# A change to a kernel

A Trainium2 kernel in raw Bass. Each change is traced through the code before it is run; then its result is given, and at the end why.

## The inputs

The reference program's inputs, by name, type and shape:

~~~text
x: float32 [128, 768]
src: int32 [2176]
dst: int32 [2176]
edge_attr_256: float32 [2176, 256]
L0_gnn_Wn: float32 [768, 768]
L0_gnn_bn: float32 [768]
L0_gnn_We: float32 [768, 256]
L0_gnn_be: float32 [768]
L0_gnn_W1: float32 [3, 768, 1536]
L0_gnn_b1: float32 [3, 768]
L0_gnn_ln_g: float32 [3, 768]
L0_gnn_ln_b: float32 [3, 768]
L0_gnn_W2: float32 [3, 768, 768]
L0_gnn_b2: float32 [3, 768]
L0_gnn_Wqkv: float32 [2304, 768]
L0_gnn_bqkv: float32 [2304]
L0_gnn_Wo: float32 [768, 768]
L0_gnn_bo: float32 [768]
L1_gnn_W: float32 [64, 64]
L1_gnn_attn_l: float32 [1, 12, 64]
L1_gnn_attn_r: float32 [1, 12, 64]
L1_gnn_W_res: float32 [64, 64]
L2_gnn_W1: float32 [768, 768]
L2_gnn_att_src1: float32 [768]
L2_gnn_att_dst1: float32 [768]
L2_gnn_b1: float32 [768]
L2_gnn_W2: float32 [768, 768]
L2_gnn_att_src2: float32 [768]
L2_gnn_att_dst2: float32 [768]
L2_gnn_b2: float32 [768]
L3_gnn_W1: float32 [768, 1024]
L3_gnn_a_src1: float32 [4, 256]
L3_gnn_a_dst1: float32 [4, 256]
L3_gnn_b1: float32 [1024]
L3_gnn_g1: float32 [1024]
L3_gnn_be1: float32 [1024]
L3_gnn_Wr1: float32 [768, 1024]
L3_gnn_br1: float32 [1024]
L3_gnn_W2: float32 [1024, 768]
L3_gnn_a_src2: float32 [1, 768]
L3_gnn_a_dst2: float32 [1, 768]
L3_gnn_b2: float32 [768]
L3_gnn_g2: float32 [768]
L3_gnn_be2: float32 [768]
L3_gnn_Wr2: float32 [1024, 768]
L3_gnn_br2: float32 [768]
~~~

## The kernel

This version passes the check below. Parts that the changes do not touch are left out, as marked.

~~~python
import concourse.bass as bass
from concourse import mybir
from contextlib import ExitStack
F32 = mybir.dt.float32
BF16 = mybir.dt.bfloat16
F32R = mybir.dt.float32r
I32 = mybir.dt.int32
ALU = mybir.AluOpType
ACT = mybir.ActivationFunctionType
AX = mybir.AxisListType
P = 128
D = 768
DE = 256
E = 2176
EC = E // P
KC = D // P
HALF = D // 2
HC = 3
LAYERS = 3
H0, DH = 8, 96
H1, O1 = 12, 64
H3, O3 = 4, 256
D3 = H3 * O3
K3 = D3 // P
SLOPE = 0.2
EPS = 1e-5
MASKED = -1e30
UNIT = 1536
REGION = 9
RING = 2 * REGION
U_WN, U_WE, U_LAYER, U_Q, U_K, U_V, U_WO, U_C1, U_C2 = 0, 3, 9, 36, 39, 42, 45, 48, 51
U_G1, U_R1, U_G2, U_R2, U_END = 54, 58, 62, 66, 70
PRELUDE = 4
VECTOR_LOW = [0, 1, 2, 4, 5, 7, 8]
POOL_LOW = [3, 6]
EDGE_CUTS = [0, EC // 2, EC]
def place(u):
    if u < PRELUDE:
        return (RING - PRELUDE + u) * UNIT
    return (0 if u < U_Q else u // REGION % 2) * REGION * UNIT + u % REGION * UNIT
LATE = [*range(U_V, U_V + 3), *range(U_WO, U_WO + 3), *range(U_G1, U_R1), *range(U_G2, U_END)]
def high_place(u):
    if U_V <= u < U_V + 3:
        return (u - U_V) * UNIT
    if U_WO <= u < U_WO + 3:
        return (3 + u - U_WO) * UNIT
    if U_G1 <= u < U_R1:
        return (REGION + u - U_G1) * UNIT
    if U_G2 <= u < U_END:
        return (u - U_G2) * UNIT
    return (REGION + u % REGION) * UNIT
def unit_index(u):
    return u if u < PRELUDE else u - (REGION - PRELUDE)
ROWS = [
    [("bn", D)] + [("b1", LAYERS * D), ("b2", LAYERS * D)] + [("bo", D), ("c2b", D)],
    [("bqkv", 3 * D), ("g1b", D3), ("g2b", D), ("r2b", D), ("ln2b", D)],
]
ROW_BASE = [0, 32]
ROW_LEN = [sum(n for _, n in g) for g in ROWS]
ROW_COLS = [n // P for n in ROW_LEN]
ROW_AT = {}
for _g, _rows in enumerate(ROWS):
    _at = 0
    for _name, _n in _rows:
        ROW_AT[_name] = (_g, _at)
        _at += _n
COL_BE, COL_C1B, COL_G1G, COL_G1B, COL_LNG = 0, KC, 2 * KC, 2 * KC + K3, 2 * KC + 2 * K3
COL_LNB = COL_LNG + LAYERS * KC
COL_R1B = COL_LNB + LAYERS * KC
COLS = COL_R1B + K3
ATT_AT = {"c1": (0, 2 * D), "c2": (2 * D, 2 * D), "g1": (4 * D, 2 * D3), "g2": (4 * D + 2 * D3, 2 * D)}
CONV = {"c1": 0, "c2": 1, "g1": 2, "g2": 3}
W_START, W_WEIGHTS, W_HOTS, W_NORM, W_PROB, W_BLOCK, W_COPY, W_B1 = 8, 12, 8, 10, 4, 12, 2, 6
DST = 32
TERMS = {"c1": 1, "c2": 2}
GAIN2_AT = 6 * D + 2 * D3
def gnn_kernel(nc, x_in, src_in, dst_in, edge_in, stream_in, cols_in, rows_in, blk_in, blka_in, att_in, out):
    ctx = ExitStack()
    with ctx:
        def sb(name, shape, dt=F32):
            return ctx.enter_context(nc.sbuf_tensor(name, shape, dt))
        sems = {}
        def sem(name):
            if name not in sems:
                sems[name] = ctx.enter_context(nc.semaphore(name))
            return sems[name]
        def sb_under(name, shape, parts):
            with nc.sbuf_tensor(name, shape, F32) as whole:
                pass
            return whole, [sb(*p) for p in parts]
        ring, (lows_r, highs_r) = sb_under("ring", [P, RING * UNIT], [("lows", [P, REGION * UNIT], F32R),
                                                                      ("highs", [P, REGION * UNIT], F32R)])
        def rounded(at, n):
            if at < REGION * UNIT:
                return lows_r[:, at:at + n]
            return highs_r[:, at - REGION * UNIT:at - REGION * UNIT + n]
        row3 = sb("row3", [P, max(ROW_LEN)], BF16)
        ones3 = sb("ones3", [P, P], BF16)
# ... lines 99 to 119 left out
        hidT = sb("hidT", [P, K3, P])
        norm = sb("norm", [P, D3])
        edge_sum = norm[:, 0:DE]
        edge_sumT = norm[:, DE:2 * DE].rearrange("p (k n) -> p k n", k=2)
        h_nat = sb("h_nat", [P, D3])
        pair = sb("pair", [P, 2, D])
# ... lines 126 to 138 left out
        RG = 2 * H1 * P + 4 * D + 4 * H0 * P - D
        with nc.sbuf_tensor("edge_parts", [P, EC * (2 * P + DE)], F32R) as edge_parts:
# ... lines 141 to 143 left out
        deep_high, deep_low = (act_parts[:, i * D3:(i + 1) * D3].rearrange("p (k n) -> p k n", k=K3) for i in (1, 2))
        assert 3 * D3 <= 4 * D
        agg_high, agg_low, hid_high, hid_low, act_high, act_low = (
            act_parts[:, i * D:(i + 1) * D].rearrange("p (k n) -> p k n", k=KC) for i in range(6))
        def part(at, n):
            return region[:, at:at + n]
# ... lines 150 to 153 left out
        features_low = lows_r[:, E0:E0 + EC * DE].rearrange("p (k n) -> p k n", k=EC)
        assert EC * DE <= 3 * UNIT
        TAIL = EC * (2 * P + DE)
        rows_f, rows_r = part(TAIL, sum(ROW_COLS)), part(TAIL + sum(ROW_COLS), sum(ROW_COLS))
        colf, maskf = part(TAIL + 2 * sum(ROW_COLS), P), part(TAIL + 2 * sum(ROW_COLS) + P, 2 * P)
        assert TAIL + 2 * sum(ROW_COLS) + 3 * P <= RG
        junk = [nodes[:, 0:HALF], nodes[:, HALF:D]]
        w_l = part(0, H1 * P).rearrange("p (h n) -> p h n", h=H1)
        w_r = part(H1 * P, H1 * P).rearrange("p (h n) -> p h n", h=H1)
        A0 = 2 * H1 * P
        q_nat, k_nat, v_nat = (part(A0 + i * D, D) for i in range(3))
        qT, kT, prob, probT = (part(A0 + 3 * D + i * H0 * P, H0 * P).rearrange("p (h n) -> p h n", h=H0)
                               for i in range(4))
        e12 = part(A0, H1 * P).rearrange("p (h n) -> p h n", h=H1)
# ... lines 168 to 172 left out
        gain2 = part(V0 + 2 * D3 + 2 * D, D)
        assert V0 + 2 * D3 + 3 * D <= RG - 6 * D + D3
        watt = {n: sb("watt_" + n, [P, KC, DST + 1]) for n in ("c1", "c2")}
        pair_l = sb("pair_l", [DST + 1, P])
        pair_r = sb("pair_r", [DST + 1, P])
        wpart = sb("wpart", [P, 2, 2, KC])
        bank = [ctx.enter_context(nc.psum_tensor(f"bank{i}", [P, 512], F32)) for i in range(8)]
        A, T, G = bank[0:4], bank[4:6], bank[6:8]
        NB = [G[0], G[1], A[0], A[1]]
        scratch = nc.dram_tensor("row_parts", [3, sum(ROW_LEN)], BF16).ap()
        block = ctx.enter_context(nc.Block())
        @block.sync
        def _(sp):
            def load(row, at, j):
                sp.dma_start(ring[:, at:at + UNIT],
                             stream_in[bass.ds(row, 1), :, :].rearrange("o p n -> (o p) n")
                             ).then_inc(sem(f"weights{j}_in"), 16)
            def load_edges(i):
                k = slice(EDGE_CUTS[i], EDGE_CUTS[i + 1])
                sp.dma_start(features[:, k, :], edge_in[:, k, :]).then_inc(sem(f"edges{i}_in"), 16)
            def load_vectors(name):
                at, n = ATT_AT[name]
                sp.dma_start(att[name], att_in[:, at:at + n].partition_broadcast(P)).then_inc(sem(name + "_att_in"), 16)
# ... lines 196 to 220 left out
            for j in range(REGION):
                if j < PRELUDE:
                    sp.wait_ge(sem(f"weights{j}_in"), 16)
                if j == REGION - 3:
                    sp.wait_ge(sem("edge_sums"), 1)
                load(PRELUDE + j, j * UNIT, j)
            load_vectors("c1")
            def layer_read(l, j):
                sp.wait_ge(sem("hidden_proj" if j < 6 else "update_proj"),
                           2 * l + 1 + (j // 3 if j < 6 else int(j > 6)))
                sp.nop(nofuse=True)
                sp.wait_ge(sem(f"weights{j}_in"), 16 * l + (32 if j < PRELUDE else 16))
                sp.nop(nofuse=True)
            with sp.Fori(0, LAYERS - 1) as l:
# ... lines 235 to 237 left out
            def follow(u):
                j = u % REGION
                sp.wait_ge(sem(f"weights{j}_in"), 16 * (u // REGION - (0 if j < PRELUDE else 1)))
                load(unit_index(u), place(u), j)
            for u in range(U_Q, U_V):
                layer_read(LAYERS - 1, u % REGION)
                load(unit_index(u), place(u), u % REGION)
            load_vectors("c2")
            for u in range(U_C1, U_C2):
                sp.wait_ge(sem(f"weights{u % REGION}_in"), 16 * (U_Q // REGION + (1 if u % REGION < PRELUDE else 0)))
                load(unit_index(u), place(u), u % REGION)
            for u in range(U_V, U_V + 3):
                layer_read(LAYERS - 1, u % REGION)
                load(unit_index(u), place(u), u % REGION)
            for u in range(U_C2, U_C2 + 3):
                follow(u)
            sp.wait_ge(sem("q_proj"), 2)
            for u in range(U_WO, U_WO + 3):
                follow(u)
            sp.wait_ge(sem("v_proj"), 2)
            for u in (*range(U_G1, U_G1 + 3), *range(U_G1 + 6, U_G1 + REGION)):
                follow(u)
            sp.wait_ge(sem("out_proj"), 2)
            for u in range(U_G1 + 3, U_G1 + 6):
                follow(u)
            sp.wait_ge(sem("b1_agg"), 2)
            load_vectors("g1")
            load_vectors("g2")
            sp.dma_start(gain2, att_in[:, GAIN2_AT:GAIN2_AT + D].partition_broadcast(P)).then_inc(sem("gain2_in"), 16)
            sp.wait_ge(sem("c1_proj"), 2)
            sp.wait_ge(sem("c1_watt"), 1)
            for u in range(U_R2 + 1, U_R2 + 3):
                follow(u)
            sp.wait_ge(sem("c2_proj"), 1)
            sp.wait_ge(sem("c2_watt"), 1)
            follow(U_R2 + 3)
            sp.wait_ge(sem("g1_proj"), 2)
            for u in range(U_G1 + REGION, U_R2 + 1):
                follow(u)
            for i in range(2):
                sp.wait_ge(sem("out_ready"), i + 1)
                sp.dma_start(out[:, i * HALF:(i + 1) * HALF], norm[:, i * HALF:(i + 1) * HALF]
                             ).then_inc(sem("out_stored"), 16)
            sp.wait_ge(sem("out_stored"), 32)
        @block.gpsimd
        def _(pool):
            pool.memset(warm[:, :], 0.0).then_inc(sem("warm"), 1)
            pool.iota(iota_i[:, 0:P], [[1, P]], base=0, channel_multiplier=-1).then_inc(sem("iotas"), 1)
            pool.iota(iota_i[:, P:2 * P], [[1, P]], base=0, channel_multiplier=0).then_inc(sem("iotas"), 1)
            pool.memset(onesf[:, :], 1.0).then_inc(sem("constants"), 1)
            pool.memset(ones3[:, :], 1.0).then_inc(sem("constants"), 1)
            pool.memset(mhalf[:, :], -0.5).then_inc(sem("mhalf"), 1)
            pool.memset(bd[:, :], 0.0).then_inc(sem("bd_zero"), 1)
            pool.wait_ge(sem("mhalf"), 1)
            for n in ("c1", "c2"):
                pool.memset(watt[n][:, :, :], 0.0).then_inc(sem("rows_zero"), 1)
            for i, t in enumerate((pair_l, pair_r)):
                pool.memset(t[:, :], 0.0).then_inc(sem("rows_zero"), 1)
# ... lines 296 to 299 left out
            def low_parts(l):
                for i, j in enumerate(POOL_LOW):
                    pool.wait_ge(sem("weight_high"), REGION * l + (j + 1))
                    pool.nop(nofuse=True)
                    u = slice(j * UNIT, (j + 1) * UNIT)
                    pool.tensor_tensor(lows_r[:, u], ring[:, u], highs_r[:, u].bitcast(F32), ALU.subtract
                                       ).then_inc(sem("weight_low_pool"), 1)
                    pool.wait_ge(sem("weight_low_pool"), len(POOL_LOW) * l + (i + 1))
                    pool.nop(nofuse=True)
            low_parts(0)
            def reciprocal_deviation(n):
                pool.wait_ge(sem("ln_var"), n + 1)
                pool.tensor_tensor(rstd[:, :], veps[:, :], mhalf[:, :], ALU.pow).then_inc(sem("ln_rstd"), 1)
# ... lines 313 to 330 left out
            def late_low(u):
                n = LATE.index(u)
                pool.wait_ge(sem("late_high"), n + 1)
                pool.tensor_tensor(rounded(place(u), UNIT), ring[:, place(u):place(u) + UNIT],
                                   rounded(high_place(u), UNIT).bitcast(F32), ALU.subtract
                                   ).then_inc(sem("late_low"), 1)
                pool.wait_ge(sem("late_low"), n + 1)
            for u in range(U_V, U_V + 3):
                late_low(u)
            for u in range(U_WO, U_WO + 3):
                late_low(u)
            reciprocal_deviation(LAYERS)
# ... lines 343 to 352 left out
            reciprocal_deviation(LAYERS + 5)
        @block.tensor
        def _(pe):
            def keep_warm(bank_, n):
                for _ in range(n):
                    pe.matmul(bank_[:, :], warm[:, 0:P], warm[:, :], start=True, stop=True)
            def arrived(u, j):
                pe.wait_ge(sem(f"weights{j}_in"), 16 * (u // REGION + (1 if j < PRELUDE else 0)))
            def add_row(dst, name, at, n, start=False, stop=True):
                g, off = ROW_AT[name]
                b = ROW_BASE[g]
                return pe.matmul(dst[:, 0:n], ones3[b:b + 3, :], row3[b:b + 3, bass.ds(at + off, n)],
                                 start=start, stop=stop)
            def products(u0, bank_, lhsT, chunks, half, w, ks, ready=None, stop=False):
                for k in ks:
                    b = (half * chunks + k) * w
                    u = u0 + b // UNIT
                    if b % UNIT == 0 or k == ks[0]:
                        arrived(u, u % REGION)
                    if ready is not None:
                        ready(k)
                    o = place(u) + b % UNIT
                    mm = pe.matmul(bank_[:, 0:w], lhsT[:, k, :], ring[:, o:o + w],
                                   start=(k == 0), stop=(stop and k == chunks - 1))
                return mm
            def project(u0, banks, lhsT, chunks, done, row=None, at=0, more=None, w=HALF, ready=None):
                for half in range(2):
                    mm = products(u0, banks[half], lhsT, chunks, half, w, range(chunks),
                                  ready if half == 0 else None, stop=row is None)
                    if row is not None:
                        mm = add_row(banks[half], row, at + half * w, w)
                    mm.then_inc(sem(done), 1)
                    if more is not None:
                        more(half)
            def layer_unit(l, j):
                if j in POOL_LOW:
                    pe.wait_ge(sem("weight_low_pool"), len(POOL_LOW) * l + (POOL_LOW.index(j) + 1))
                else:
                    pe.wait_ge(sem("weight_low"), len(VECTOR_LOW) * l + (VECTOR_LOW.index(j) + 1))
# ... lines 392 to 404 left out
                                pe.wait_ge(sem("late_low"), LATE.index(u) + 1)
# ... lines 406 to 413 left out
            def late_project(u0, banks, parts_, done, row, at, ready=None, more=None):
                for half in range(2):
                    late_products(u0, banks[half], parts_, KC, half, HALF, ready=ready if half == 0 else None)
                    add_row(banks[half], row, at + half * HALF, HALF).then_inc(sem(done), 1)
                    if more is not None:
                        more(half)
            def halves_of_actT(n):
                def ready(k):
                    if k % HC == 0:
                        pe.wait_ge(sem("actT"), n + k // HC)
                return ready
            def transposes(src, banks, done, per=HC, n=KC):
                for c in range(n):
                    mm = pe.transpose(banks[c // per][:, (c % per) * P:(c % per + 1) * P],
                                      src[:, c * P:(c + 1) * P], ident[:, :])
                    if c % per == per - 1:
                        mm.then_inc(sem(done), 1)
            def edge_sums(i, low=False):
                for k in range(EDGE_CUTS[i], EDGE_CUTS[i + 1]):
                    o, moving = (P, features_low) if low else (0, src_edge)
                    mm = pe.matmul(G[0][:, o:P + DE], dst_hot[:, k, :], moving[:, k, :],
                                   start=(k == 0 and not low), stop=True, skip_group_check=True)
                return mm
            pe.wait_ge(sem("warm"), 1)
            keep_warm(A[3], W_START)
            pe.wait_ge(sem("x_in"), 16)
            pe.wait_ge(sem("ident"), 1)
            transposes(x, T, "actT_psum")
            keep_warm(A[3], W_WEIGHTS)
            products(U_WN, A[0], actT, KC, 0, HALF, range(4), halves_of_actT(1))
            keep_warm(A[3], W_HOTS)
            for i in range(2):
                pe.wait_ge(sem("one_hots"), 2)
                pe.wait_ge(sem("features_high"), i + 1)
                edge_sums(i)
            for i in range(2):
                pe.wait_ge(sem("features_low"), i + 1)
                mm = edge_sums(i, low=True)
            mm.then_inc(sem("edge_sums"), 1)
            products(U_WN, A[0], actT, KC, 0, HALF, range(4, KC))
            pe.wait_ge(sem("constants"), 2)
            pe.wait_ge(sem("rows_ready"), 32)
            add_row(A[0], "bn", 0, HALF).then_inc(sem("node_proj"), 1)
            pe.wait_ge(sem("cnt"), 1)
            pe.transpose(T[0][:, 0:P], cnt[:, :], ident[:, :]).then_inc(sem("graph_T"), 1)
            pe.wait_ge(sem("edge_sum"), 1)
            pe.transpose(T[1][:, 0:P], edge_sum[:, 0:P], ident[:, :])
            pe.transpose(T[1][:, P:2 * P], edge_sum[:, P:2 * P], ident[:, :]).then_inc(sem("graph_T"), 1)
            products(U_WN, A[1], actT, KC, 1, HALF, range(KC))
            add_row(A[1], "bn", HALF, HALF).then_inc(sem("node_proj"), 1)
            pe.wait_ge(sem("cntT"), 1)
            pe.wait_ge(sem("nodes"), 1)
            pe.matmul(A[0][:, 0:P], onesf[:, :], cntT[:, :], start=True, stop=True).then_inc(sem("deg_rows"), 1)
            pe.wait_ge(sem("edge_sumT"), 1)
            arrived(U_WE, U_WE)
            for c in range(KC):
                for k in range(2):
                    o = place(U_WE) + k * D + c * P
                    mm = pe.matmul(A[2 + c // HC][:, (c % HC) * P:(c % HC + 1) * P], ring[:, o:o + P],
                                   edge_sumT[:, k, :], start=(k == 0), stop=(k == 1))
# ... lines 474 to 481 left out
            def split_products(l, bank_, b0, xs, bias, done):
                for k, (high, _, ready, _) in enumerate(xs):
                    b = b0 + k * HALF
                    ready()
                    if b % UNIT == 0 or k == 0:
                        layer_unit(l, b // UNIT)
                    pe.matmul(bank_[:, 0:HALF], high, highs_r[:, b:b + HALF],
                              start=(k == 0), stop=False)
                    pe.matmul(bank_[:, 0:HALF], high, lows_r[:, b:b + HALF],
                              start=False, stop=False)
                for k, (_, low, _, ready) in enumerate(xs):
                    b = b0 + k * HALF
                    ready()
                    pe.matmul(bank_[:, 0:HALF], low, highs_r[:, b:b + HALF],
                              start=False, stop=False)
                add_row(bank_, *bias).then_inc(sem(done), 1)
            def after(*waits):
                def ready():
                    for name, value in waits:
                        pe.wait_ge(sem(name), value)
                return ready
            def layer(l):
                for half in range(2):
                    pe.wait_ge(sem("nodes"), 2 * l + (half + 1))
                    for c in range(HC):
                        cc = half * HC + c
                        mm = pe.transpose(T[half][:, c * P:(c + 1) * P], nodes[:, cc * P:(cc + 1) * P], ident[:, :])
                    mm.then_inc(sem("actT_psum"), 1)
                    for c in range(HC):
                        cc = half * HC + c
                        mm = pe.matmul(G[half][:, c * P:(c + 1) * P], nodes[:, cc * P:(cc + 1) * P], mixT[:, :],
                                       start=True, stop=True)
                    mm.then_inc(sem("agg_psum"), 1)
                xs = [(act_high[:, k, :], act_low[:, k, :],
                       after(*([("act_high", 2 * l + (1 + k // HC))] if k % HC == 0 else [])),
                       after(*([("act_low", 2 * l + (1 + k // HC))] if k % HC == 0 else []))) for k in range(KC)]
                xs += [(agg_high[:, k, :], agg_low[:, k, :],
                        after(*([("agg_high", 2 * l + (1 + k // HC))] if k % HC == 0 else [])),
                        after(*([("agg_low", 2 * l + (1 + k // HC))] if k % HC == 0 else []))) for k in range(KC)]
                for half in range(2):
                    split_products(l, A[half], half * 2 * KC * HALF, xs, ("b1", l * D + half * HALF, HALF),
                                   "hidden_proj")
                keep_warm(A[2], W_NORM)
                for c in range(KC):
                    if c < 2:
                        pe.wait_ge(sem("hidden_norm_a"), 2 * l + (c + 1))
                    if c == HC:
                        pe.wait_ge(sem("hidden_norm_b"), l + 1)
                    pe.transpose(T[c // HC][:, (c % HC) * P:(c % HC + 1) * P], norm[:, c * P:(c + 1) * P],
                                 ident[:, :]).then_inc(sem("hidT_psum"), 1)
                xs = [(hid_high[:, k, :], hid_low[:, k, :],
                       after(("hid_high_a", HC * l + (k + 1)) if k < HC else ("hid_high_b", l + 1)),
                       after(("hid_low", 2 * l + (1 + k // HC)))) for k in range(KC)]
                for half in range(2):
                    split_products(l, A[2 + half], (2 * 2 * KC + half * KC) * HALF, xs,
                                   ("b2", l * D + half * HALF, HALF), "update_proj")
            with pe.Fori(0, LAYERS) as l:
                layer(l)
            for half in range(2):
                pe.wait_ge(sem("nodes"), 2 * LAYERS + half + 1)
                for c in range(HC):
                    cc = half * HC + c
                    mm = pe.transpose(T[half][:, c * P:(c + 1) * P], nodes[:, cc * P:(cc + 1) * P], ident[:, :])
                mm.then_inc(sem("actT_psum"), 1)
            late_project(U_Q, A[0:2], (act_high, act_low), "q_proj", "bqkv", 0,
                         lambda which, k: pe.wait_ge(sem("act_" + which), 2 * LAYERS + k // HC + 1)
                         if k % HC == 0 else None)
            project(U_K, A[2:4], actT, KC, "k_proj", "bqkv", D, ready=halves_of_actT(3))
            def head_transposes(src, banks, done):
                for h in range(H0):
                    mm = pe.transpose(banks[h // 4][0:DH, (h % 4) * P:(h % 4 + 1) * P],
                                      src[:, h * DH:(h + 1) * DH], ident[:, :])
                    if h % 4 == 3:
                        mm.then_inc(sem(done), 1)
            def between(half):
                if half == 0:
                    pe.wait_ge(sem("q_nat"), 2)
                    head_transposes(q_nat, T, "qT_psum")
                    pe.wait_ge(sem("k_nat"), 2)
                    head_transposes(k_nat, A[0:2], "kT_psum")
            late_project(U_V, G, (act_high, act_low), "v_proj", "bqkv", 2 * D, more=between)
            for b in range(2):
                pe.wait_ge(sem("qT"), b + 1)
                pe.wait_ge(sem("kT"), b + 1)
                for h in range(4 * b, 4 * b + 4):
                    mm = pe.matmul(A[2 + b][:, (h % 4) * P:(h % 4 + 1) * P], qT[0:DH, h, :], kT[0:DH, h, :],
                                   start=True, stop=True)
                mm.then_inc(sem("scores"), 1)
            pe.wait_ge(sem("v_nat"), 2)
            for b in range(2):
                keep_warm(G[0], W_PROB)
                pe.wait_ge(sem("prob"), b + 1)
                for h in range(4 * b, 4 * b + 4):
                    mm = pe.transpose(T[b][:, (h % 4) * P:(h % 4 + 1) * P], prob[:, h, :], ident[:, :])
                mm.then_inc(sem("probT_psum"), 1)
            for b in range(2):
                pe.wait_ge(sem("probT"), b + 1)
                for h in range(4 * b, 4 * b + 4):
                    mm = pe.matmul(A[b][:, (h % 4) * DH:(h % 4 + 1) * DH], probT[:, h, :],
                                   v_nat[:, h * DH:(h + 1) * DH], start=True, stop=True)
                mm.then_inc(sem("attn_psum"), 1)
            for half in range(2):
                pe.wait_ge(sem("attended"), half + 1)
                for c in range(HC):
                    cc = half * HC + c
                    mm = pe.transpose(G[half][:, c * P:(c + 1) * P], norm[:, cc * P:(cc + 1) * P], ident[:, :])
                mm.then_inc(sem("attnT_psum"), 1)
            late_project(U_WO, A[2:4], (hid_high, hid_low), "out_proj", "bo", 0,
                         lambda which, k: pe.wait_ge(sem("attnT_" + which), k // HC + 1) if k % HC == 0 else None)
            def x_transposes(n):
                keep_warm(G[0], W_BLOCK)
                for half in range(2):
                    pe.wait_ge(sem("x_ready"), 2 * n + half + 1)
                    for c in range(HC):
                        cc = half * HC + c
                        mm = pe.transpose(T[half][:, c * P:(c + 1) * P], x[:, cc * P:(cc + 1) * P], ident[:, :])
                    mm.then_inc(sem("actT_psum"), 1)
                keep_warm(G[0], W_COPY)
            x_transposes(0)
            pe.wait_ge(sem("actT"), 6)
            pe.wait_ge(sem("bd"), 4)
            pe.wait_ge(sem("masks"), 2)
            pe.wait_ge(sem("w_lr"), 4)
            EB = [G[0], G[1], T[0]]
            for b in range(3):
                pe.matmul(EB[b][:, :], identb[:, :], mask1[:, :, :].rearrange("p h n -> p (h n)"),
                          start=True, stop=True)
                for h in range(4 * b, 4 * b + 4):
                    o = EB[b][:, (h % 4) * P:(h % 4 + 1) * P]
                    pe.matmul(o, w_l[:, h, :], actT[:, h // 2, :], start=False, stop=True, skip_group_check=True)
                    mm = pe.matmul(o, actT[:, h // 2, :], w_r[:, h, :], start=False, stop=True,
                                   skip_group_check=True)
                mm.then_inc(sem("b1_logits"), 1)
            for c in range(KC):
                mm = pe.matmul(A[c // HC][:, (c % HC) * P:(c % HC + 1) * P], actT[:, c, :], bd[:, 0:P],
                               start=True, stop=True)
                if c % HC == HC - 1:
                    mm.then_inc(sem("ft_psum"), 1)
            for c in range(KC):
                pe.matmul(A[2 + c // HC][:, (c % HC) * P:(c % HC + 1) * P], actT[:, c, :], bd[:, P:2 * P],
                          start=(c % HC == 0), stop=True, skip_group_check=True)
            keep_warm(T[1], W_B1)
            pe.wait_ge(sem("ft"), 2)
            AB = [A[0], A[1], T[1]]
            for b in range(3):
                if b > 0:
                    keep_warm(T[1] if b == 1 else G[0], W_B1)
                pe.wait_ge(sem("b1_alpha"), b + 1)
                for h in range(4 * b, 4 * b + 4):
                    mm = pe.transpose(AB[b][:, (h % 4) * P:(h % 4 + 1) * P], e12[:, h, :], ident[:, :])
                mm.then_inc(sem("b1_alphaT_psum"), 1)
            for h in range(H1):
                if h % 4 == 0:
                    pe.wait_ge(sem("b1_alphaT"), h // 4 + 1)
                mm = pe.matmul(A[2 + h // 6][:, (h % 6) * O1:(h % 6 + 1) * O1], alphaT12[:, h, :],
                               h_nat[:, h * O1:(h + 1) * O1], start=False, stop=True, skip_group_check=True)
                if h % 6 == 5:
                    mm.then_inc(sem("b1_agg"), 1)
            def terms(lhsT, name, ready=None):
                pe.wait_ge(sem(name + "_watt"), 1)
                for k in range(KC):
                    if ready is not None:
                        ready(k)
                    mm = pe.matmul(G[1][0:DST + 1, 0:P], watt[name][:, k, :], lhsT[:, k, :],
                                   start=(k == 0), stop=(k == KC - 1))
                mm.then_inc(sem("conv_terms"), 1)
            def logits(eb, heads, name):
                pe.matmul(eb[:, 0:heads * P], identb[:, :], mask2[:, 0:heads, :].rearrange("p h n -> p (h n)"),
                          start=True, stop=False)
                pe.wait_ge(sem("conv_diag"), CONV[name] + 1)
                if name in watt:
                    mm = pe.matmul(eb[:, 0:P], pair_l[:, :], pair_r[:, :], start=False, stop=True)
                else:
                    mm = pe.matmul(eb[:, 0:heads * P], onesf[:, :],
                                   diag4[:, 0:heads, :].rearrange("p h n -> p (h n)"), start=False, stop=True)
                mm.then_inc(sem("conv_logits"), 1)
            def alpha_transposes(ab, heads, name):
                pe.wait_ge(sem("conv_alpha"), CONV[name] + 1)
                for h in range(heads):
                    mm = pe.transpose(ab[:, h * P:(h + 1) * P], e4[:, h, :], ident[:, :])
                mm.then_inc(sem("conv_alphaT_psum"), 1)
            def convolve(u0, banks, lhsT, name):
                products(u0, banks[0], lhsT, KC, 0, HALF, range(KC), stop=True).then_inc(sem(name + "_proj"), 1)
                logits(G[0], 1, name)
                products(u0, banks[1], lhsT, KC, 1, HALF, range(KC - 1))
                alpha_transposes(G[1], 1, name)
                products(u0, banks[1], lhsT, KC, 1, HALF, [KC - 1], stop=True).then_inc(sem(name + "_proj"), 1)
                pe.wait_ge(sem("conv_alphaT"), CONV[name] + 1)
            x_transposes(1)
            pe.wait_ge(sem("actT"), 8)
            terms(actT, "c1")
            convolve(U_C1, A[0:2], actT, "c1")
            for c in range(KC):
                if c % HC == 0:
# ... lines 676 to 678 left out
            def c1_out(k):
                pe.wait_ge(sem("c1_outT_a" if k < HC else "c1_outT_b"), k % HC + 1)
            terms(hidT, "c2", c1_out)
            convolve(U_C2, A[2:4], hidT, "c2")
            for half in range(2):
                pe.wait_ge(sem("conv_h"), 2 * CONV["c2"] + half + 1)
# ... lines 685 to 688 left out
            for half in range(2):
                late_products(U_G1, A[half], (act_high, act_low), KC, half, 512, stop=True, ready=None if half else (
                    lambda which, k: pe.wait_ge(sem("act_" + which), 2 * LAYERS + 3 + k // HC)
                    if k % HC == 0 else None)).then_inc(sem("g1_proj"), 1)
            pe.wait_ge(sem("actT"), 10)
            def residual(cs):
                for c in cs:
                    for k in range(KC):
                        b = (c // 4 * KC + k) * 512
                        if c % 4 == 0 and b % UNIT == 0:
                            arrived(U_R1 + b // UNIT, (U_R1 + b // UNIT) % REGION)
                        o = place(U_R1 + b // UNIT) + b % UNIT + c % 4 * P
                        mm = pe.matmul(A[2 + c // 4][:, (c % 4) * P:(c % 4 + 1) * P], ring[:, o:o + P],
                                       actT[:, k, :], start=(k == 0), stop=(k == KC - 1))
                    if c % 4 == 3:
                        mm.then_inc(sem("r1_proj"), 1)
            residual(range(2))
            logits(G[0], H3, "g1")
            residual(range(2, 7))
            alpha_transposes(G[1], H3, "g1")
            residual([7])
            pe.wait_ge(sem("conv_alphaT"), CONV["g1"] + 1)
            for half in range(2):
                add_row(T[half], "g1b", half * 512, 512, start=True)
                pe.wait_ge(sem("conv_h"), 2 * CONV["g1"] + half + 1)
                for h in (2 * half, 2 * half + 1):
                    mm = pe.matmul(T[half][:, (h % 2) * O3:(h % 2 + 1) * O3], alphaT4[:, h, :],
                                   h_nat[:, h * O3:(h + 1) * O3], start=False, stop=True, skip_group_check=True)
                mm.then_inc(sem("g1_agg"), 1)
            keep_warm(A[0], W_NORM)
            for c in range(K3):
                if c % 4 == 0:
                    pe.wait_ge(sem("g1_norm"), c // 4 + 1)
                mm = pe.transpose(NB[c // 2][:, (c % 2) * P:(c % 2 + 1) * P], norm[:, c * P:(c + 1) * P],
                                  ident[:, :])
                if c % 2 == 1:
                    mm.then_inc(sem("g1_normT_psum"), 1)
            deep = (deep_high, deep_low)
            for half in range(2):
                late_products(U_G2, T[half], deep, K3, half, HALF, ["high"],
                              None if half else lambda which, k: pe.wait_ge(sem("g1_outT"), k + 1))
            for half in range(2):
                late_products(U_G2, T[half], deep, K3, half, HALF, ["low"], stop=True, ready=None if half else (
                    lambda which, k: pe.wait_ge(sem("deep_low"), k // 4 + 1) if k % 4 == 0 else None)
                              ).then_inc(sem("g2_proj"), 1)
            def second_residual(half, passes, ks=range(K3)):
                late_products(U_R2, A[2 + half], deep, K3, half, HALF, passes, ks=ks)
            def residual_rows(half):
                add_row(A[2 + half], "r2b", half * HALF, HALF, stop=False)
                add_row(A[2 + half], "ln2b", half * HALF, HALF).then_inc(sem("r2_proj"), 1)
            second_residual(0, ["high"])
# ... lines 740 to 752 left out
            residual_rows(1)
        @block.scalar
        def _(act):
            def copy_actT(n):
                for half in range(2):
                    act.wait_ge(sem("actT_psum"), n + half + 1)
                    act.copy(actT[:, half * HC:(half + 1) * HC, :].rearrange("p k n -> p (k n)"),
                             T[half][:, 0:HALF]).then_inc(sem("actT"), 1)
            def high_part(l, j):
                act.wait_ge(sem(f"weights{j}_in"), 16 * l + (32 if j < PRELUDE else 16))
                act.nop(nofuse=True)
                u = slice(j * UNIT, (j + 1) * UNIT)
                act.copy(highs_r[:, u], ring[:, u]).then_inc(sem("weight_high"), 1)
            copy_actT(0)
            for i in range(2):
                k = slice(EDGE_CUTS[i], EDGE_CUTS[i + 1])
                act.wait_ge(sem(f"edges{i}_in"), 16)
                act.copy(src_edge[:, k, P:P + DE], features[:, k, :]).then_inc(sem("features_high"), 1)
            act.wait_ge(sem("cnt"), 1)
            act.copy(edge_sum[:, :], G[0][:, P:P + DE]).then_inc(sem("edge_sum"), 1)
            act.wait_ge(sem("graph_T"), 2)
            act.copy(edge_sumT[:, :, :].rearrange("p k n -> p (k n)"), T[1][:, 0:2 * P]
                     ).then_inc(sem("edge_sumT"), 1)
            high_part(0, 0)
            high_part(0, 1)
            act.wait_ge(sem("deg_rows"), 1)
            act.copy(degB[:, :], A[0][:, 0:P]).then_inc(sem("degB"), 1)
            act.wait_ge(sem("wlr_psum"), 1)
            act.copy(wlr[:, :], A[0][:, 0:2 * H1]).then_inc(sem("wlr"), 1)
            high_part(0, 2)
            def layer(l):
                for half in range(2):
                    s = slice(half * HC, (half + 1) * HC)
                    act.wait_ge(sem("actT_psum"), 2 * l + (3 + half))
                    act.copy(act_high[:, s, :].rearrange("p k n -> p (k n)"), T[half][:, 0:HALF]
                             ).then_inc(sem("act_high"), 1)
                for half in range(2):
                    s = slice(half * HC, (half + 1) * HC)
                    act.wait_ge(sem("agg_full"), 2 * l + (half + 1))
                    act.copy(agg_high[:, s, :].rearrange("p k n -> p (k n)"),
                             agg_full[:, s, :].rearrange("p k n -> p (k n)")).then_inc(sem("agg_high"), 1)
                for j in range(3, REGION):
# ... lines 795 to 798 left out
                act.wait_ge(sem("ln_shift"), l + 1)
                act.activation(norm[:, HALF:D], A[1][:, 0:HALF], ACT.Identity, bias=mrs[:, 0:1],
                               scale=rstd[:, 0:1]).then_inc(sem("hidden_norm_b"), 1)
                act.wait_ge(sem("lncol"), 2 * l + 2)
# ... lines 803 to 812 left out
            def high_copies(n, banks, dst, src_ready, done):
                for half in range(2):
                    act.wait_ge(sem(src_ready), n + half + 1)
                    act.copy(dst[:, half * HC:(half + 1) * HC, :].rearrange("p k n -> p (k n)"),
                             banks[half][:, 0:HALF]).then_inc(sem(done), 1)
            def late_high(u):
                act.wait_ge(sem(f"weights{u % REGION}_in"), 16 * (u // REGION + (1 if u % REGION < PRELUDE else 0)))
                act.copy(rounded(high_place(u), UNIT), ring[:, place(u):place(u) + UNIT]
                         ).then_inc(sem("late_high"), 1)
            high_copies(2 * LAYERS + 2, T, act_high, "actT_psum", "act_high")
            copy_actT(2 * LAYERS + 2)
            act.wait_ge(sem("q_proj"), 2)
            for u in range(U_V, U_V + 3):
                late_high(u)
            for half in range(2):
                act.wait_ge(sem("k_proj"), half + 1)
                act.copy(k_nat[:, half * HALF:(half + 1) * HALF], A[2 + half][:, 0:HALF]).then_inc(sem("k_nat"), 1)
            for b in range(2):
                act.wait_ge(sem("qT_psum"), b + 1)
                act.copy(qT[0:DH, 4 * b:4 * b + 4, :].rearrange("p h n -> p (h n)"), T[b][0:DH, :]
                         ).then_inc(sem("qT"), 1)
            for b in range(2):
                act.wait_ge(sem("kT_psum"), b + 1)
                act.copy(kT[0:DH, 4 * b:4 * b + 4, :].rearrange("p h n -> p (h n)"), A[b][0:DH, :]
                         ).then_inc(sem("kT"), 1)
            late_high(U_WO)
            for half in range(2):
                act.wait_ge(sem("v_proj"), half + 1)
                act.copy(v_nat[:, half * HALF:(half + 1) * HALF], G[half][:, 0:HALF]).then_inc(sem("v_nat"), 1)
            late_high(U_WO + 1)
            for b in range(2):
                act.wait_ge(sem("score_shift"), b + 1)
                pb = prob[:, 4 * b:4 * b + 4, :].rearrange("p h n -> p (h n)")
                act.activation(pb, pb, ACT.Exp).then_inc(sem("prob"), 1)
            act.wait_ge(sem("probT_psum"), 1)
            act.copy(probT[:, 0:4, :].rearrange("p h n -> p (h n)"), T[0][:, :]).then_inc(sem("probT"), 1)
            act.wait_ge(sem("probT_psum"), 2)
            act.copy(probT[:, 4:8, :].rearrange("p h n -> p (h n)"), T[1][:, :]).then_inc(sem("probT"), 1)
            late_high(U_WO + 2)
            high_copies(0, G, hid_high, "attnT_psum", "attnT_high")
            copy_actT(2 * LAYERS + 4)
            EB = [G[0], G[1], T[0]]
# ... lines 855 to 858 left out
            for b in range(3):
# ... lines 860 to 863 left out
                if b < 2:
                    act.wait_ge(sem("ft_psum"), b + 1)
                    act.copy(h_nat[:, b * HALF:(b + 1) * HALF], A[b][:, 0:HALF]).then_inc(sem("ft"), 1)
            AB = [A[0], A[1], T[1]]
            for b in range(3):
                act.wait_ge(sem("b1_alphaT_psum"), b + 1)
                act.copy(alphaT12[:, 4 * b:4 * b + 4, :].rearrange("p h n -> p (h n)"), AB[b][:, :]
                         ).then_inc(sem("b1_alphaT"), 1)
            def copy_h(banks, w, half, name):
                act.wait_ge(sem(name + "_proj"), half + 1)
                act.copy(h_nat[:, half * w:(half + 1) * w], banks[half][:, 0:w]).then_inc(sem("conv_h"), 1)
            def raw_logits(heads, name):
                act.wait_ge(sem("conv_logits"), CONV[name] + 1)
                for h in range(heads):
                    if name in watt:
                        ins = act.copy(e4[:, h, :], G[0][:, h * P:(h + 1) * P])
                    else:
                        ins = act.activation(e4[:, h, :], G[0][:, h * P:(h + 1) * P], ACT.Identity,
                                             bias=small[:, heads + h:heads + h + 1])
                ins.then_inc(sem("conv_raw"), 1)
            def exponentials(heads, name):
                act.wait_ge(sem("conv_max"), CONV[name] + 1)
                for h in range(heads):
                    ins = act.activation(e4[:, h, :], e4[:, h, :], ACT.Exp, bias=small[:, 8 + h:9 + h])
                ins.then_inc(sem("conv_exp"), 1)
            def copy_alphaT(heads, name):
                act.wait_ge(sem("conv_alphaT_psum"), CONV[name] + 1)
                act.copy(alphaT4[:, 0:heads, :].rearrange("p h n -> p (h n)"), G[1][:, 0:heads * P]
                         ).then_inc(sem("conv_alphaT"), 1)
            copy_actT(2 * LAYERS + 6)
# ... lines 894 to 936 left out
            copy_alphaT(1, "g2")
        @block.vector
        def _(v):
            done = [0]
            def step(ins):
                done[0] = done[0] + 1
                ins.then_inc(sem("vector_step"), 1)
                v.wait_ge(sem("vector_step"), done[0])
# ... lines 945 to 968 left out
            def low_part(l, j):
                v.wait_ge(sem("weight_high"), REGION * l + (j + 1))
                u = slice(j * UNIT, (j + 1) * UNIT)
                v.tensor_tensor(lows_r[:, u], ring[:, u], highs_r[:, u].bitcast(F32), ALU.subtract
                                ).then_inc(sem("weight_low"), 1)
# ... lines 974 to 977 left out
            def copy_nodes(half):
                v.wait_ge(sem("node_proj"), half + 1)
                v.tensor_copy(nodes[:, half * HALF:(half + 1) * HALF], A[half][:, 0:HALF]).then_inc(sem("nodes"), 1)
# ... lines 981 to 1010 left out
            def row_variance():
                step(v.bn_aggr(mv[:, :], stats[:, :]))
                v.tensor_scalar(veps[:, :], mv[:, 1:2], EPS, None, ALU.add).then_inc(sem("ln_var"), 1)
            def row_stats(n):
                row_variance()
                v.wait_ge(sem("ln_rstd"), n + 1)
            def normalise(dst, src):
                return v.tensor_scalar(dst, src, mv[:, 0:1], rstd[:, 0:1], ALU.subtract, ALU.mult)
            def leaky(e):
                return v.scalar_tensor_tensor(e, e, SLOPE, e, ALU.mult, ALU.max)
            def half_of(t, half):
                return t[:, half * HC:(half + 1) * HC, :].rearrange("p k n -> p (k n)")
            def low_copies(n, banks, high, low, high_ready, done):
                for half in range(2):
                    v.wait_ge(sem(high_ready), n + half + 1)
                    v.tensor_tensor(half_of(low, half), banks[half][:, 0:HALF], half_of(high, half).bitcast(F32),
                                    ALU.subtract).then_inc(sem(done), 1)
            def layer(l):
# ... lines 1029 to 1056 left out
                v.tensor_scalar(mrs[:, :], mv[:, 0:1], rstd[:, 0:1], -1.0, ALU.mult, ALU.mult
                                ).then_inc(sem("ln_shift"), 1)
                normalise(norm[:, 0:P], A[0][:, 0:P]).then_inc(sem("hidden_norm_a"), 1)
                normalise(norm[:, P:HALF], A[0][:, P:HALF]).then_inc(sem("hidden_norm_a"), 1)
                v.wait_ge(sem("hidT_psum"), KC * l + KC)
                v.wait_ge(sem("lncol"), 2 * l + 2)
# ... lines 1063 to 1081 left out
            LINKS = 4
# ... lines 1083 to 1088 left out
            def junk_of_two():
                if weighed[0] >= 2:
                    v.wait_ge(sem("weighed"), weighed[0] - 1)
                return junk[weighed[0] % 2]
            def weigh(name, u0, blocks=range(2 * KC)):
                v.wait_ge(sem(name + "_att_in"), 16)
                for b in blocks:
                    half, k = b // KC, b % KC
                    u = u0 + b * HALF // UNIT
                    if b * HALF % UNIT == 0 or b == blocks[0]:
                        v.wait_ge(sem(f"weights{u % REGION}_in"),
                                  16 * (u // REGION + (1 if u % REGION < PRELUDE else 0)))
                    at = place(u) + b * HALF % UNIT
# ... lines 1102 to 1119 left out
            v.wait_ge(sem("actT_psum"), 2 * LAYERS + 4)
            weigh("c1", U_C1)
            for half in range(2):
                v.wait_ge(sem("q_proj"), half + 1)
                v.tensor_scalar(q_nat[:, half * HALF:(half + 1) * HALF], A[half][:, 0:HALF], DH ** -0.5, None,
                                ALU.mult).then_inc(sem("q_nat"), 1)
            weigh("c2", U_C2, range(KC))
            for b in range(2):
                v.wait_ge(sem("scores"), b + 1)
# ... lines 1129 to 1133 left out
            for b in range(2):
                v.wait_ge(sem("prob"), b + 1)
                step(v.tensor_reduce(small[:, 24 + 4 * b:28 + 4 * b], prob[:, 4 * b:4 * b + 4, :], AX.X, ALU.add))
            step(v.reciprocal(small[:, 32:40], small[:, 24:32]))
# ... lines 1138 to 1143 left out
            def block_end(banks, name, n):
                for half in range(2):
                    v.wait_ge(sem(name), half + 1)
                    s = slice(half * HALF, (half + 1) * HALF)
                    step(v.tensor_tensor(x[:, s], banks[half][:, 0:HALF], x[:, s], ALU.add))
                    step(v.bn_stats(stats[:, 6 * half:6 * half + 6], x[:, s]))
                row_stats(n)
                for half in range(2):
                    s = slice(half * HALF, (half + 1) * HALF)
                    normalise(x[:, s], x[:, s]).then_inc(sem("x_ready"), 1)
# ... lines 1154 to 1253 left out
            for half in range(2):
                normalise(norm[:, half * 512:(half + 1) * 512], T[half][:, :]).then_inc(sem("g1_norm"), 1)
            def deep_sum(dst, c):
                return v.scalar_tensor_tensor(dst, A[2 + c // 4][:, (c % 4) * P:(c % 4 + 1) * P],
                                              cols[:, COL_R1B + c:COL_R1B + c + 1], hidT[:, c, :], ALU.add, ALU.add)
# ... lines 1259 to 1274 left out
            def add_residual(half):
                v.wait_ge(sem("r2_proj"), half + 1)
                s = slice(half * HALF, (half + 1) * HALF)
                step(v.tensor_tensor(x[:, s], A[2 + half][:, 0:HALF], x[:, s], ALU.add))
# ... lines 1279 to 1297 left out
            for half in range(2):
                s = slice(half * HALF, (half + 1) * HALF)
                normalise(norm[:, s], x[:, s]).then_inc(sem("out_ready"), 1)
def _np_inputs(inputs):
    import numpy as np
    a = {k: np.asarray(v) for k, v in inputs.items()}
    def halves(wT, w):
        n_in, n_out = wT.shape
        return wT.reshape(n_in // P, P, n_out // w, w).transpose(1, 2, 0, 3).reshape(P, -1)
# ... lines 1307 to 1317 left out
    def columns(v):
        return v.reshape(-1, P).T
# ... lines 1320 to 1336 left out
def kernel(**inputs):
# ... lines 1338 to 1342 left out
    for name, a in _np_inputs(inputs).items():
        a = np.ascontiguousarray(a)
        arrays[f"in_{name}"] = a
        args.append(nc.dram_tensor(f"in_{name}", a.shape, mybir.dt.from_np(a.dtype), kind="ExternalInput").ap())
    out = nc.dram_tensor("out_x", (P, D), F32, kind="ExternalOutput").ap()
# ... lines 1348 to 1350 left out
~~~

## The check

Each version is built for the chip and then run in the instruction-level simulator with its race detector on. The run must end, and the outputs must be finite and agree with the reference within bounds. A version can fail by a data race, a semaphore race, a deadlock, NaN or inf, wrong values, a read of memory that it has not written, or a refusal by the build. The simulator fills memory that was never written with NaN and refuses most reads of bytes that still belong to an earlier tile.

## Change 1, to the kernel above

~~~diff
--- before.py
+++ after.py
@@ -271,7 +271,6 @@
             sp.wait_ge(sem("c2_proj"), 1)
             sp.wait_ge(sem("c2_watt"), 1)
             follow(U_R2 + 3)
-            sp.wait_ge(sem("g1_proj"), 2)
             for u in range(U_G1 + REGION, U_R2 + 1):
                 follow(u)
             for i in range(2):
~~~

### Trace

1. The diff has one hunk. It deletes `sp.wait_ge(sem("g1_proj"), 2)` on the sync queue, just before `for u in range(U_G1 + REGION, U_R2 + 1): follow(u)`. It touches semaphore `g1_proj` as a wait only, units 63 to 66, the ring slots they load, and `weights0_in` to `weights3_in`. No shape, bank or increment changes.

2. Destinations of the four loads. `U_G1 + REGION` is 63 and `U_R2 + 1` is 67, so u runs over 63, 64, 65, 66. `place(u)` uses `u // REGION % 2`: 63 // 9 = 7, which is odd, so the region is the upper one. u % 9 gives 0, 1, 2, 3. The loads write ring slots 9, 10, 11, 12, which are `highs_r` slots 0 to 3, since `lows` and `highs` lie under `ring`.

3. What else lives in those slots? Raw WO units 45 to 47 are at highs 0 to 2 (45 // 9 = 5), and C1 unit 48 is at highs 3. Those uses are old: the sync queue already waits for `out_proj` at 2 and `c1_proj` at 2 earlier in its stream.
   A newer tenant is given by `high_place`: for `U_G1 <= u < U_R1` it returns `(REGION + u - U_G1) * UNIT`. Units 54, 55, 56, 57 give slots 9, 10, 11, 12. The rounded high parts of the g1 weights therefore occupy exactly the four slots that units 63 to 66 overwrite.

4. Who uses the g1 high parts? `late_high(u)` writes `rounded(high_place(u), UNIT)` on the scalar queue, and `late_low(u)` reads it back on the Pool queue. The tensor queue runs `late_products(U_G1, A[half], (act_high, act_low), ...)` with `.then_inc(sem("g1_proj"), 1)` for half 0 and half 1. The body of `late_products` is partly left out, as are the g1 calls of `late_high` and `late_low`; the visible wait `pe.wait_ge(sem("late_low"), LATE.index(u) + 1)` and the high/low layout fix what it multiplies. `g1_proj` at 2 marked the end of both halves.

5. Question: do the remaining sync waits imply that those reads are over? The nearest are `c2_proj` at 1 and `c2_watt` at 1, followed by `follow(U_R2 + 3)`.
   In `convolve`, `c2_proj` reaches 1 after the first half of c2. The tensor queue must then still do `logits`, the second half, `alpha_transposes`, the wait for `conv_alphaT`, and a wait on `conv_h`, all before `late_products(U_G1, ...)`. So these waits are met before the g1 reads even begin.

6. Question: does `follow` itself order them? For u = 63, j = 0 it waits for `weights0_in` at 16 * 7 = 112. Unit 54's load brings the count there, as the tensor side's `16 * (u // REGION + 1)` = 112 for unit 54 agrees. Trip u = 64 waits on `weights1_in` at 112, and the last trip, u = 66, on `weights3_in` at 112. Each says that g1 raw data has landed in lows 0 to 3; none says that its high copy was written or read. Unit 69's wait is `weights6_in` at 96, likewise only an arrival. Nothing here covers the reads.

7. Could the consumers be held back until the new load lands? `late_low` waits on `late_high`, and `late_high(54)` waits on `weights0_in` at 112, which is below the 128 that load 63 produces. So no edge runs in either direction. The Trainium skill's page on DMA says that the ordering available is a wait on a semaphore before the dependent transfer is issued. DMA ports are separate from the engine ports, so nothing stalls the write either.

8. Semaphore counts: the sync queue waits for 112 before each further increment of the same semaphore, so a wait at 112 cannot be met by a partial mixture with load 63. Passing that threshold early does not misname which data landed. No fault found there.

9. Hang: only a wait was removed, and the later waits on `out_ready` and `out_stored` keep their increments. No cycle arises.

10. Weighing: the DMA into highs 0 to 3 can be issued after c2's first half, while the g1 high parts there are still to be written or read for both halves of `g1_proj`. This unordered access exists on every schedule. Wrong g1 values may follow if the load lands early, but the race is met first. The forecast is a data race between the loads of units 63 to 66 and the g1 high-part accesses.

Verdict before the run: it fails with a data race (chance of passing: 3 in 100).

### Result

The version failed with a data race.

~~~text
RaceCondition: Single-core race (core 0)
WRITE(ring) without proper synchronization with prior op READ(highs) which is Pool instruction #42, but this WRITE is only synchronized with Pool instructions through #41. The current op is SDMA packets on HWDGE queue of SP (qSPDynamicHW) engines 0,1,2,3,4,5,6,7,8,9,10,11,12,13,14,15 (#83 on engine 0).
Prior Instruction I-425 :  PL TensorTensor wait:S[late_high]>=7 out=[dt.float32r@lows_set:[[13824, 128], [1, 1536]]] in=[dt.float32@ring_set:[[27648, 128], [1, 1536]], dt.float32@highs_set:[[13824, 128], [1, 1536]]] op=AluOpType.subtract  update:S[late_low]++1
Current Instruction I-310 :  SP DMACopy wait:S[weights0_in]>=112 out=[dt.float32@ring_set+13824:[[27648, 128], [1, 1536]]] in=[dt.float32@in_stream_set+11403264:[[1536, 128], [1, 1536]]] queue=qSPDynamicHW mode=Copy oob_is_err=True cce_op=AluOpType.bypass single_packet=False ant_dge_precooked=True  update:S[weights0_in]+=16
~~~

## Why change 1 failed

Another version passed the same check. Against the failing version (the hunks that bear on the fault; 8 others are left out):

~~~diff
--- before.py
+++ after.py
@@ -271,6 +272,7 @@
             sp.wait_ge(sem("c2_proj"), 1)
             sp.wait_ge(sem("c2_watt"), 1)
             follow(U_R2 + 3)
+            sp.wait_ge(sem("g1_proj"), 2)
             for u in range(U_G1 + REGION, U_R2 + 1):
                 follow(u)
             for i in range(2):
~~~

Removing `sp.wait_ge(sem("g1_proj"), 2)` lets `follow(U_G1 + REGION)` load unit 63 too early. `place(63)` is ring slot 9, because 63 // 9 = 7 is odd: offset 9 * 1536 = 13824, the offset in I-310. `high_place(54)` names the same bytes, `highs` slot 0.

I-425 waits for `late_high` at 7. Since `LATE.index(54)` is 6, it is `late_low(54)`, which reads those bytes as its second input. I-310 waits only for `weights0_in` at 112, which says that raw unit 54 has arrived, not that its high part has been used. The remaining sync waits order the load after Pool instructions only through #41; the read is #42.

The repair that matters restores the wait. The g1 products increment `g1_proj`, and a tensor wait on `late_low` stands in front of late products (the body of `late_products` is partly left out). So `g1_proj` at 2 likely implies that the Pool reads and both g1 halves are finished. That is a cure, not a silenced check.

The deciding rule comes from the code and the message; the Trainium skill's DMA page adds that a completion semaphore is the ordering available for dependent transfers. A chip has no other order here, so raw later weights could replace g1 high parts before use (not run).

The 8 other hunks are not printed here, so what they change cannot be checked on this page; the printed hunk puts back exactly the line that change 1 deleted.

The trace in hindsight. The forecast was right. Steps 3 to 6 decided it: slots 9 to 12 hold the g1 high parts, and the surviving waits `c2_proj`, `c2_watt` and `weights0_in` at 112 do not cover their readers. Step 4 left the calls of `late_low` for g1 and the body of `late_products` as unseen, and said so; the message confirms that `late_low(54)` exists as I-425. Step 5 argues from the tensor queue alone, so its closing words about the g1 reads are shown only for the matmuls; the message supplies the Pool side: the synchronisation stops one instruction short. Whether the scalar write or the matmul reads race as well is likely but not named by the message. The trace named no separate second fault.

To carry over. When a wait before a ring reload is removed, list every tenant of the destination slots, rounded copies under another name included, and check that a remaining wait covers each tenant's last reader, not only the arrival of data.
